# A change to a kernel

A Trainium2 kernel in raw Bass. Each change is traced through the code before it is run; then its result is given, and at the end why.

## The inputs

From the reference program:

~~~python
kernel_name = 'mk_gnn_resnorm_d2_gnn_r16_c739b2'
~~~

The reference program's inputs, by name, type and shape:

~~~text
x: float32 [6250, 256]
src: int32 [100000]
dst: int32 [100000]
edge_attr_64: float32 [100000, 64]
L0_gnn_W1: float32 [320, 256]
L0_gnn_b1: float32 [256]
L0_gnn_W2: float32 [256, 256]
L0_gnn_b2: float32 [256]
L0_gnn_Wg: float32 [320, 256]
L0_gnn_bg: float32 [256]
L0_gnn_gamma: float32 [256]
L0_gnn_beta: float32 [256]
L1_gnn_W: float32 [256, 256]
L1_gnn_b: float32 [256]
~~~

## The kernel

This version passes the check below. Parts that the changes do not touch are left out, as marked.

~~~python
import math
from contextlib import ExitStack
import numpy as np
import concourse.bass as bass
import concourse.mybir as mybir
P = 128
GROUP = 512
TILES = 4
STEP = 2 * TILES
HOP_SLOTS = 4
HOT_TURNS = 4
HOP_STEP = HOP_SLOTS * TILES
# ... lines 13 to 43 left out
def wait_count(engine, semaphore, count):
    if not isinstance(count, int) or count > 0:
        engine.wait_ge(semaphore, count)
class Dense:
    def __init__(self, nodes, edges, blocks):
# ... lines 49 to 53 left out
        self.runs = [(n, end, many, width) for (n, many, width), (end, *_) in zip(RUNS, RUNS[1:] + ((self.tiles,),))]
        self.units = [(n, many, width) for first, end, many, width in self.runs for n in range(first, end, many)]
        self.shared = sum(n < CARRY_FROM for n, _, _ in self.units)
        self.first, self.last, self.start, self.tile_start = [], [], [0], [0]
        for k in range(SEGMENTS):
            self.first.append(0 if k == 0 else min(u for u, (n, many, _) in enumerate(self.units)
                                                   if self.upper[n + many] >= self.span * k))
            self.last.append(max(u for u, (n, _, _) in enumerate(self.units) if self.lower[n] < self.span * (k + 1)))
# ... lines 62 to 67 left out
    def tiles_of_segment(self, k):
        n, many, _ = self.units[self.last[k]]
# ... lines 70 to 75 left out
    def tile_entries_of(self, e):
        k, (n, many, _) = self.segment(e), self.unit(e)
# ... lines 78 to 82 left out
    def pieces(self, k):
        tiles = self.tiles_of_segment(k)
        e = self.start[k]
        for first, end, many, _ in self.runs:
            first, end = max(first, tiles[0]), min(end, tiles[-1] + 1)
            if first < end:
                yield e, e + (end - first) // many, slice(first, end, many)
# ... lines 90 to 96 left out
    def touches(self, e):
        n, _, width = self.unit(e)
# ... lines 99 to 102 left out
    def banks_of(self, e):
        wide = self.unit(e)[2] * self.per_block > 512
        return [2 * (e % 2), 2 * (e % 2) + 1] if wide else [e % 4]
    def last_in_banks(self, e):
        return max([f for f in range(max(0, e - 6), e) if set(self.banks_of(f)) & set(self.banks_of(e))], default=-1)
    def tensor_cost(self, e):
        _, many, width = self.unit(e)
# ... lines 110 to 112 left out
    def turns(self, groups):
# ... lines 114 to 116 left out
        for _ in range(groups):
# ... lines 118 to 133 left out
def gnn_kernel(nc, x, src, dst, edge_attr, W1, b1, W2, b2, Wg, bg, gamma, beta, Wl, bl, out):
    N, H = x.shape
    E, DE = edge_attr.shape
    KC = H // P
    H2 = 2 * H
    NG = -(-E // GROUP)
# ... lines 140 to 142 left out
    OVERLAP = NG * GROUP - E
# ... lines 144 to 148 left out
    assert KC * P == H and 2 * DE == P and NG % HOP_SLOTS == 0 and R <= P and OVERLAP < GROUP
# ... lines 150 to 156 left out
    entry_of = [e for e in range(NE) for _ in tile_entries[e]]
    DR = DENSE // 2
    SPARSE = NG - DENSE
    WIDEST = max(width for _, _, width in RUNS)
    PITCH = plan.span + WIDEST
    assert DENSE % 2 == 0 and (RUN + 1) * P < 2048 and plan.first[0] == 0 and SHARED < plan.first[1]
    assert all((end - first) % many == 0 for first, end, many, _ in plan.runs)
    assert all(w * NB <= 512 or w % 2 == 0 and w * NB <= 1024 for _, _, w in RUNS)
# ... lines 165 to 168 left out
    w_l_saved = nc.dram_tensor("w_l_saved", (P, KC * H), F32, kind="Internal").ap()
    counts_saved = nc.dram_tensor("counts_saved", (NM - BLOCKS, P, NB, P), F16, kind="Internal").ap()
    with ExitStack() as ctx:
# ... lines 172 to 175 left out
        banks = ctx.enter_context(nc.psum_tensor("banks", [P, 8, 512], F32))
# ... lines 177 to 179 left out
        def at(name, offset, shape, dt=F32):
            return nc.alloc_sbuf_tensor_at(name, shape, dt, offset=arena_at + offset).ap()
        x3_room = at("x3_room", 0, [P, NB * H])
        EDGE_AT = 50176
        w_e_hi = at("w_e_hi", EDGE_AT, [P, H2], F32R)
        w_e_lo = at("w_e_lo", EDGE_AT + 2048, [P, H2], F32R)
        w_2_hi = at("w_2_hi", EDGE_AT + 4096, [P, KC, H], F32R)
        w_2_lo = at("w_2_lo", EDGE_AT + 6144, [P, KC, H], F32R)
        bias_in = at("bias_in", EDGE_AT + 8192, [P, H2])
        bias_core = at("bias_core", 111232, [P, H])
        ea = at("ea", EDGE_AT + 12288, [P, 2, TILES, DE])
        ea_turned_sb = at("ea_turned_sb", EDGE_AT + 14336, [P, 2, GROUP], F32R)
        gate = [at("gate0", EDGE_AT + 18432, [P, TILES, H]), at("gate1", 107136, [P, TILES, H])]
        x_turned_sb = at("x_turned_sb", EDGE_AT + 22528, [P, 2, KC, P])
        HIDDEN_HI_AT = ((75264, 77312), (EDGE_AT + 22528, EDGE_AT + 8192))
        HIDDEN_LO_AT = ((79360, 81408), (EDGE_AT + 10240, 99968))
        hidden_hi, hidden_lo = ([[at(f"{name}{s}{k}", places[s][k], [P, GROUP], F32R) for k in range(KC)] for s in range(2)]
                                for name, places in (("hidden_hi", HIDDEN_HI_AT), ("hidden_lo", HIDDEN_LO_AT)))
# ... lines 198 to 204 stand in the diff
        def scratch(name, k, dt=F32):
            return at(name, 75264 + k * ROW if k < 3 else 99904 + (k - 3) * ROW, [P, ND], dt)
        src_i, low_i, high_i = (scratch(n, k, I32) for k, n in enumerate(("src_i", "low_i", "high_i")))
        dst_c, high_c, min_c, span_c, dense_a = (scratch(n, k + 3) for k, n in enumerate(
            ("dst_c", "high_c", "min_c", "span_c", "dense_a")))
        dense_b, dense_v, dense_n = (scratch(n, k) for k, n in enumerate(("dense_b", "dense_v", "dense_n")))
        assert 75264 + 3 * ROW <= 83456 and 91712 + 4 * NB * WIDEST <= 99904
        parts = at("parts", 0, [P, NB, H2], F16)
        counts = at("counts", EDGE_AT, [P, NB, PITCH], F16)
# ... lines 214 to 217 left out
        h_turned_sb = at("h_turned_sb", LAST_AT + 14336, [P, 2, KC, P])
        w_l_turned = at("w_l_turned", LAST_CODES, [P, KC, H])
# ... lines 220 to 224 left out
        (last_scale, last_mean, last_less, last_shift, less_top, sums, lse) = (
            at(n, 115072 + 224 * k, [P, NB]) for k, n in enumerate(
                ("last_scale", "last_mean", "last_less", "last_shift", "less_top", "sums", "lse")))
        NODE_AT, CODES_AT, CODE_ROOM = 102016, 102784, 1824
        assert 91712 + STEP * HP * 4 <= 99968 and NODE_AT + 608 + 8 * CHUNK <= CODES_AT and KC == 2
        assert EDGE_AT + NB * PITCH * 2 <= NODE_AT and LAST_AT + 16384 <= CODES_AT + 1568
        codes_at = [CODES_AT + CODE_ROOM * n for n in range(CODES)]
        codes = [at(f"codes{n}", where, [P, NB * WIDEST], F16) for n, where in enumerate(codes_at)]
        low_hot = [at(f"low_hot{n}", where + 1568, [P, P], F16) for n, where in enumerate(codes_at)]
# ... lines 234 to 249 left out
        ident = sb("ident", [P, P])
        ones = sb("ones", [P, P])
        iota = sb("iota", [P, P])
        wide = sb("wide", [P, NB * WIDEST], F16)
# ... lines 254 to 257 left out
        pair = 2 * GROUP
# ... lines 259 to 293 left out
        gathered = sb("gathered", [P, 2, TILES, H2])
        start_room = gathered[:, :, :, :].rearrange("p s j n -> p (s j n)")
        w_e = start_room[:, 0:H2]
        w_l = start_room[:, H2:H2 + KC * H].rearrange("p (k n) -> p k n", k=KC)
        w_2 = start_room[:, 2 * H2:3 * H2].rearrange("p (k n) -> p k n", k=KC)
        w_l_store = start_room[:, 3 * H2:3 * H2 + KC * H]
# ... lines 300 to 302 left out
        stats = at("stats", NODE_AT, [P, 2, CHUNK, 6])
        moments = at("moments", NODE_AT + 352, [P, 2, CHUNK, 2])
        squares = at("squares", NODE_AT + 480, [P, 2, CHUNK])
        guess = at("guess", NODE_AT + 544, [P, 2, CHUNK])
        term = at("term", NODE_AT + 608, [P, 2, CHUNK])
        deviation = at("deviation", 106880, [P, 2, 2, CHUNK])
        shift = at("shift", 106880 + 128, [P, 2, CHUNK])
        w_x = room[:, 0:KC * H2].rearrange("p (k n) -> p k n", k=KC)
        msg = room[:, 0:STEP * H].rearrange("p (u n) -> p u n", u=STEP)
        names = """rows_loaded wx_loaded setup_loaded consts_ready iota_made agg_cleared rows_made tables_turned
# ... lines 313 to 319 stand in the diff
        slow_begun part_free
        codes_ready column_cleared built strip_ready evac_done column_added
        far_signed far_free far_ready far_spread far_hot far_gathered far_copied
        h_turned h_ready logits_done logit_rows logit_top expd y_added y_stats y_moments lse_ready
        y_deviation y_shift y_ready_act y_ready_dve""".split()
        S = {n: sem(n) for n in names}
        for c in range(NC):
            S[f"x_loaded{c}"] = sem(f"x_loaded{c}")
            S[f"x3_moved{c}"] = sem(f"x3_moved{c}")
            S[f"scaled{c}"] = sem(f"scaled{c}")
        for k in range(2):
            for n in ("hot_ready scattered agg_added slow_hot slow_scattered slow_added multiplied dense_half "
                      "dense_added part_upper part_ready").split():
                S[f"h{k}_{n}"] = sem(f"h{k}_{n}")
            for n in ("p_gathered", "ea_loaded", "hop_stored", "y_stored"):
# ... lines 335 to 348 left out
                step(g // 2, g % 2)
            with engine.Fori(1, R - 3) as i:
                for s in range(2):
                    step(i, s)
            for g in range(NG - 6, last):
                step(g // 2, g % 2)
        def msg_of(table, s, half):
            return table[:, TILES * s + 2 * half:TILES * s + 2 * half + 2, 0:H]
        def at_group(stage, i, s, lag):
# ... lines 358 to 363 stand in the diff
            rows = table[:, w:w + 1, 0:columns] if isinstance(w, int) else table[:, ds(w, 1), 0:columns]
            return rows.rearrange("p a n -> p (a n)")
        HOP_PAIRS = (2 * PAIRED - DENSE) // 2
        assert 0 < 2 * HOP_PAIRS <= SPARSE
        def add_of(turn):
            return turn // 2 if turn < 2 * HOP_PAIRS else turn - HOP_PAIRS
        def opens_bank(turn):
            return turn == 0 or add_of(turn) != add_of(turn - 1)
        def closes_bank(turn):
# ... lines 373 to 383 left out
        def chunk_pieces(c):
            first = CHUNK * c
            whole = CHUNK - (c == NC - 1)
            pieces = [(slice(P * first, P * (first + whole)), slice(0, P), slice(first, first + whole))]
            if whole < CHUNK:
                pieces.append((slice(P * (NB - 1), N), slice(0, TAIL), slice(NB - 1, NB)))
            return pieces
        def whole_rows(c):
            return slice(P * CHUNK * c, P * CHUNK * (c + 1))
        def chunk_copies(c):
            return len(chunk_pieces(c))
        complete = [2 * math.ceil((math.ceil(E * math.sqrt(P * CHUNK * (c + 1) / N) / GROUP) + MARGIN) / 2)
# ... lines 396 to 430 left out
        def dense_until(c):
            return max([i + 1 for i, m in enumerate(late_blocks) if m // CHUNK == c], default=0)
# ... lines 433 to 456 left out
        def at_chunk(stage, half, lag, first=0):
# ... lines 458 to 496 left out
        def _(sp):
            def load_rows(to, of):
                sp.dma_start(to, of).then_inc(S["rows_loaded"], 16)
            def load_x(c):
                for rows, parts_of, tiles in chunk_pieces(c):
                    sp.dma_start(agg[parts_of, tiles, 0:H], by_block(x, rows)).then_inc(S[f"x_loaded{c}"], 16)
            pairs = 2 * GROUP
            main, full = EDGE_ROWS * pairs, (R - 1) * pairs
            for rows, index in ((dst_rows, dst), (src_rows, src)):
                load_rows(rows[0:EDGE_ROWS, :, :], index[0:main].rearrange("(r s e) -> r s e", s=2, e=GROUP))
                load_rows(rows[EDGE_ROWS:R - 1, :, :], index[main:full].rearrange("(r s e) -> r s e", s=2, e=GROUP))
                load_rows(rows[R - 1:R, 0, :], index[full:full + GROUP].rearrange("(r e) -> r e", r=1))
                load_rows(rows[R - 1:R, 1, :], index[E - GROUP:E].rearrange("(r e) -> r e", r=1))
            for c in range(NC - 1):
                load_x(c)
            sp.wait_ge(S["agg_cleared"], 1)
            load_x(NC - 1)
            sp.wait_ge(S["w_copied"], 1)
            sp.dma_start(w_l_saved, w_l_store).then_inc(S["w_l_stored"], 16)
            sp.wait_ge(S["fits_known"], 1)
            sp.wait_ge(S["agg_cleared"], 2)
            for c in range(NC):
                for rows, parts_of, tiles in chunk_pieces(c):
# ... lines 520 to 526 stand in the diff
                else:
                    rows = edge_attr[ds(GROUP * g, GROUP), :]
                sp.dma_start(ea[:, s, :, :], rows.rearrange("(p j) d -> p j d", j=TILES)).then_inc(
                    S[f"ea_loaded{s}"], 16)
            def store_parts(k, c):
                sp.wait_ge(S[f"h{k}_part_ready"], parts_until(k, c))
                for rows, parts_of, tiles in chunk_pieces(c):
                    sp.dma_start(by_block(hop_table[k], rows), parts[parts_of, tiles, :]).then_inc(S[f"hop_stored{k}"], 16)
            def keep_x3(c):
                sp.wait_ge(S["node_rows"], rows_until(c))
                if c == NC - 1:
                    sp.wait_ge(S["node_work"], NODE_END - OWN_ROWS)
                sp.dma_start(by_block(x3_saved, whole_rows(c)), x3[:, CHUNK * c:CHUNK * (c + 1), :]).then_inc(
                    S[f"x3_moved{c}"], 16)
            def load_edges(first, last):
                with sp.Fori(first, last) as i:
                    for s in range(2):
                        load_ea(i, s)
            in_order = sp.value_load(fits[0:1, 0:1], min_val=0, max_val=1)
            with sp.If(in_order):
# ... lines 547 to 565 left out
            with sp.Else():
# ... lines 567 to 575 left out
            for m in range(KEPT_BLOCKS):
                j = m % BLOCKS
                sp.wait_ge(S["evac_done"], plan.complete(m) + 1)
                sp.wait_ge(S["column_added"], added(plan.complete(m) + 1))
                sp.dma_start(counts_saved[m], counts[:, 0:NB, P * j:P * (j + 1)]).then_inc(S[f"counts_kept{j}"], 16)
            for c in in_turn:
                store_parts(1, c)
            def load_x3(q):
                c = LAST[q]
                sp.wait_ge(S[f"x3_moved{c}"], 16 * (chunk_copies(c) + KEPT))
                if q < NC - 1:
                    wait_count(sp, S[f"y_stored{q % 2}"], 16 * (q // 2))
                else:
                    sp.wait_ge(S["h1_multiplied"], NM)
                sp.dma_start(last_rows(q), by_block(x3_saved, whole_rows(c))).then_inc(S[f"x3_moved{c}"], 16)
            sp.wait_ge(S["h0_multiplied"], NM)
            sp.wait_ge(S["w_l_stored"], 16)
            sp.dma_start(w_l_turned.rearrange("p k n -> p (k n)"), w_l_saved).then_inc(S["final_loaded"], 16)
            sp.dma_start(bias_l, bl.partition_broadcast(P)).then_inc(S["final_loaded"], 16)
            for kept in range(BLOCKS):
                sp.wait_ge(S[f"counts_kept{kept}"], 16 * (KEPT_BLOCKS // BLOCKS))
            loaded = 0
            for i in range(KEPT_BLOCKS):
                if i == 0:
                    sp.wait_ge(S["part_free"], NC)
                elif i < RING:
                    sp.wait_ge(S["h1_multiplied"], BLOCKS)
                else:
# ... lines 604 to 606 left out
                    sp.wait_ge(S["h1_multiplied"], BLOCKS + i - RING + 1)
                wait_count(sp, S[f"counts_back{i % RING}"], 16 * (i // RING))
                sp.dma_start(ring[:, i % RING, :, :], counts_saved[late_blocks[BLOCKS + i]]).then_inc(
# ... lines 610 to 614 left out
            for j in range(RING):
                sp.wait_ge(S[f"counts_back{j}"], 16 * len(range(j, KEPT_BLOCKS, RING)))
            for q in range(loaded, NC):
                load_x3(q)
            for s in range(2):
                sp.wait_ge(S[f"y_stored{s}"], 16 * sum(chunk_copies(LAST[q]) for q in range(s, NC, 2)))
        @block.gpsimd
        def _(pool):
            nc.gpsimd.memset(agg[:, NB - 1, :], 0.0).then_inc(S["agg_cleared"], 1)
            nc.gpsimd.memset(ident[:, :], 0.0).then_inc(S["iota_made"], 1)
            nc.gpsimd.iota(iota_i, pattern=[[1, P]], base=0, channel_multiplier=0).then_inc(S["iota_made"], 1)
            nc.gpsimd.iota(block_i, pattern=[[-P, NB]], base=0, channel_multiplier=0).then_inc(S["iota_made"], 1)
            nc.gpsimd.iota(place_i[:, :], pattern=[[1, 1]], base=0, channel_multiplier=1).then_inc(S["iota_made"], 1)
            nc.gpsimd.iota(wide_i, pattern=[[1, NB * WIDEST]], base=0, channel_multiplier=0).then_inc(
                S["iota_made"], 1)
            pool.wait_ge(S["iota_made"], 5)
            nc.gpsimd.affine_select(out=ident[:, :], in_=ident[:, :], compare_op=ALU.not_equal, fill=1.0, base=0,
# ... lines 632 to 638 left out
            if OVERLAP:
                for table in (1, 2):
                    rows = index_rows[0:R, table, 1, :]
                    nc.gpsimd.affine_select(
                        out=rows, in_=rows, compare_op=ALU.is_ge, fill=-1.0, base=(R - 1) * 2 * GROUP - OVERLAP,
                        pattern=[[1, GROUP]], channel_multiplier=-2 * GROUP).then_inc(S["pool_masked"], 1)
# ... lines 645 to 654 left out
            def add_beta(c):
# ... lines 656 to 658 left out
                nc.gpsimd.tensor_tensor(tiles, tiles, beta_all.unsqueeze(1).to_broadcast([P, CHUNK, H]),
# ... lines 660 to 666 left out
            def lower_msg(g):
                pool.wait_ge(S["msg_upper"], 2 * g + 1)
                nc.gpsimd.tensor_tensor(msg_of(msg_lo, g % 2, 0), msg_of(msg, g % 2, 0), msg_of(msg_hi, g % 2, 0).bitcast(F32),
                                        ALU.subtract).then_inc(S["msg_split0"], 1)
            for g in range(NG):
                if g >= 4:
                    lower_msg(g - 4)
                gather(p_table, gathered, 2, 0, "p_gathered", (("hidden_product", KC), ("gate_seeded", 2)), g)
# ... lines 675 to 683 left out
        def _(pe):
            pe.wait_ge(S["consts_ready"], 2)
            def turn_x(t):
# ... lines 687 to 691 left out
                for k in range(KC):
                    last = nc.tensor.transpose(banks[:, t % 2, k * P:(k + 1) * P],
                                               agg[:, t, k * P:(k + 1) * P], ident[:, :])
                last.then_inc(S["xa_turned"], 1)
            def product_x(t):
                pe.wait_ge(S["xa_ready"], t + 1)
                wait_count(pe, S["p_ready"], t - 1)
                for k in range(KC):
                    last = nc.tensor.matmul(banks[:, 2 + t % 2, :], x_turned_sb[:, t % 2, k, :], w_x[:, k, :],
                                            start=k == 0, stop=k == KC - 1)
                last.then_inc(S["p_product"], 1)
            def turn_table(table):
# ... lines 704 to 708 left out
                for s in range(2):
                    for j in range(TILES):
                        last = nc.tensor.transpose(banks[:, 6 + s, j * R:(j + 1) * R],
                                                   index_rows[0:R, table, s, j:GROUP:TILES], ident[0:R, 0:R])
                last.then_inc(S["tables_turned"], 1)
            def turn_dense():
                pe.wait_ge(S["tables_copied"], 3)
                for bank, table in ((6, 0), (7, 2)):
                    for n in range(STEP):
                        last = nc.tensor.transpose(
                            banks[:, bank, n * DR:(n + 1) * DR],
                            index_rows[0:DR, table, n // TILES, n % TILES * P:(n % TILES + 1) * P], ident[0:DR, 0:DR])
                last.then_inc(S["dense_turned"], 1)
            def spread_bases():
# ... lines 723 to 725 left out
                nc.tensor.transpose(banks[0:1, 4, 2 * P:2 * P + R], span_max[0:R, :], ident[0:R, 0:R]).then_inc(
# ... lines 727 to 733 left out
            def turn_w():
                pe.wait_ge(S["setup_loaded"], 16 * SETUP_LOADS)
                for o in range(KC):
                    for k in range(KC):
                        at = (k * KC + o) * P
                        last = nc.tensor.transpose(banks[:, 5, at:at + P], w_l[:, o, k * P:(k + 1) * P], ident[:, :])
# ... lines 740 to 751 left out
                    turn_w()
                if t >= 1:
                    product_x(t - 1)
            pe.wait_ge(S["p_ready"], NB)
            pe.wait_ge(S["w_copied"], 1)
            pe.wait_ge(S["tables_copied"], 3)
            pe.wait_ge(S["fits_known"], 1)
            pe.wait_ge(S["w_split"], 2)
            for bank in range(2, 6):
# ... lines 761 to 771 stand in the diff
                pe.wait_ge(S[f"p_gathered{s}"], 16 * TILES * (turn + 1))
                for k in range(KC):
                    columns = slice(k * P, (k + 1) * P)
                    wait_count(pe, S["hidden_ready"], 2 * g + k - 1)
# ... lines 776 to 789 stand in the diff
            def core_product(turn, s, g):
                pe.wait_ge(S["hidden_ready"], KC * (g + 1))
# ... lines 792 to 798 stand in the diff
                                                    start=False, stop=n == len(products) - 1, skip_group_check=True)
                    last.then_inc(S["core_done"], 1)
            def scatter(turn, s, g):
                pe.wait_ge(S["hot_ready"], g + 1)
                opens, closes = not (in_pair(g) and s), not (in_pair(g) and not s)
                if opens:
                    wait_count(pe, S["agg_added"], adds_until(g))
                for j in range(TILES):
                    u = TILES * s + j
                    if j % 2 == 0:
# ... lines 809 to 829 left out
            def edge_steps(scatter_stage, looped):
                def step(i, s):
                    at_group(core_product, i, s, 0)
                    at_group(hidden_product, i, s, 2)
                    at_group(gate_product, i, s, 2)
                    at_group(scatter_stage, i, s, -1)
                    at_group(turn_ea, i, s, 4)
# ... lines 837 to 841 left out
            def build(e):
                of = plan.banks_of(e)
                wait_count(pe, S["evac_done"], plan.last_in_banks(e) + 1)
                for a in tile_entries[e]:
                    code, low, columns = codes_of(a)
                    each = columns // len(of)
# ... lines 848 to 850 left out
                    for n, bank in enumerate(of):
# ... lines 852 to 858 left out
            with pe.If(in_order):
                edge_steps(scatter, False)
                pe.wait_ge(S["hidden_ready"], KC * NG)
# ... lines 862 to 918 left out
            def turn_h(n):
# ... lines 920 to 924 left out
                for k in range(KC):
                    last = nc.tensor.transpose(banks[:, turn_bank(n), k * P:(k + 1) * P],
                                               agg[:, tile_of(n), k * P:(k + 1) * P], ident[:, :])
                last.then_inc(S["h_turned"], 1)
            def logits(n):
# ... lines 930 to 933 left out
                for k in range(KC):
                    last = nc.tensor.matmul(banks[:, logit_bank(n), 0:H], h_turned_sb[:, n % 2, k, :],
                                            w_l_turned[:, k, :], start=k == 0, stop=k == KC - 1)
# ... lines 937 to 984 left out
            def scatter_everywhere(k, g, spread_by, rows_of):
                pe.sem_inc(S["slow_begun"], 1)
                with pe.Fori(0, NB) as w:
                    pe.wait_ge(S[f"h{k}_slow_hot"], g * NB + w + 1)
                    for j in range(TILES):
                        of = rows_of(j)
                        for n, rows in enumerate(of):
# ... lines 992 to 1029 left out
        def _(act):
            def load(to, of, done):
                act.dma_start(to, of).then_inc(S[done], 16)
            for n, w in enumerate((W1, Wg)):
                cols = slice(n * H, (n + 1) * H)
# ... lines 1035 to 1037 left out
            for n, w in enumerate((W1, Wg)):
                cols = slice(n * H, (n + 1) * H)
                load(w_e[0:DE, cols], w[H:H + DE, :], "setup_loaded")
                load(w_e[DE:P, cols], w[H:H + DE, :], "setup_loaded")
# ... lines 1042 to 1044 left out
            for to, of in ((gamma_all, gamma), (beta_all, beta)):
                load(to, of.partition_broadcast(P), "setup_loaded")
            def copy_x(t):
                act.wait_ge(S["xa_turned"], t + 1)
                wait_count(act, S["p_product"], t - 1)
                nc.scalar.copy(x_turned_sb[:, t % 2, :, :].rearrange("p k n -> p (k n)"),
                               banks[:, t % 2, 0:H]).then_inc(S["xa_ready"], 1)
            def store_p(t):
                act.wait_ge(S["p_ready"], t + 1)
                count = P if t < NB - 1 else TAIL
                act.dma_start(p_table[P * t:P * t + count, :], p_t[0:count, t % P_SLOTS, :]).then_inc(
                    S[f"p_stored{t % P_SLOTS}"], 16)
            for t in range(NB + 2):
                if t < NB:
# ... lines 1059 to 1072 stand in the diff
                        wait_count(act, S["core_done"], 2 * (g - 1))
                    act.wait_ge(S["hidden_product"], 2 * g + k + 1)
                    nc.scalar.activation(hidden_hi[s][k], banks[:, k, :], ACT.Relu).then_inc(S["hidden_upper"], 1)
                return stage
            def upper_msg(half):
                def stage(turn, s, g):
                    act.wait_ge(S["msg_ready"], 2 * g + half + 1)
                    nc.scalar.copy(msg_of(msg_hi, s, half), msg_of(msg, s, half)).then_inc(S["msg_upper"], 1)
                return stage
            def seed_core(turn, s, g):
                for half in range(2):
                    wait_count(act, S["msg_ready"], 2 * g + half - 1)
                    nc.scalar.copy(banks[:, 4 + half, :].rearrange("p (j n) -> p j n", j=2),
                                   bias_core.unsqueeze(1).to_broadcast([P, 2, H])).then_inc(S["core_seeded"], 1)
# ... lines 1087 to 1093 left out
            def seed_gate(turn, s, g):
                act.wait_ge(S[f"p_gathered{s}"], 16 * TILES * (turn + 1))
                for half in range(2):
                    wait_count(act, S["gate_ready"], 2 * g + half - 1)
                    nc.scalar.copy(banks[:, 2 + half, :].rearrange("p (j n) -> p j n", j=2),
                                   gathered[:, s, 2 * half:2 * half + 2, H:H2]).then_inc(S["gate_seeded"], 1)
# ... lines 1100 to 1110 left out
                first = OWN_ROWS if c == NC - 1 else 0
                for j in range(first, CHUNK):
                    normed_row(c, j)
                for j in range(first, CHUNK):
                    scaled_row(c, j)
            def node_rows_at(g):
                for c in range(NC - 2):
                    j = g - begins[c + 1]
                    if 0 <= j < CHUNK:
                        normed_row(c, j)
# ... lines 1121 to 1128 stand in the diff
                at_group(upper_msg(0), i, s, 0)
                at_group(upper_hidden(0), i, s, 2)
                at_group(upper_msg(1), i, s, 0)
                at_group(upper_hidden(1), i, s, 2)
                at_group(seed_core, i, s, 1)
                at_group(open_gate, i, s, 2)
            def upper_rows(c):
                tiles = slice(CHUNK * c, CHUNK * (c + 1))
                act.wait_ge(S["node_scaled"], rows_until(c))
# ... lines 1138 to 1142 left out
            def upper_hop_rows(c):
                tiles = slice(CHUNK * c, CHUNK * (c + 1))
# ... lines 1145 to 1152 left out
            def load_bases(first):
                if first < NE:
                    _, values = nc.values_load_multi_w_load_instructions(
                        code_base_i[0:1, first:min(first + BASES, NE)], engines=[mybir.EngineType.Activation], min_val=0,
                        max_val=plan.span, skip_runtime_bounds_check_because="VectorE clamps code_base to 0 to plan.span")
                    coming.extend(values)
            def evacuate(e):
# ... lines 1160 to 1164 left out
                if shared:
                    wait_count(act, S["column_added"], e - STRIPS + 1)
                    nc.scalar.copy(strips[:, e % STRIPS, :], banks[:, plan.banks_of(e)[0], 0:NB]).then_inc(
# ... lines 1168 to 1177 left out
                nc.scalar.copy(in_blocks_of(e, coming.pop(0) + shared, width - shared), product_of(e, int(shared))).then_inc(
                    S["evac_done"], 1)
            def copy_h(n):
                act.wait_ge(S["h_turned"], n + 1)
                wait_count(act, S["logits_done"], n - 1)
                nc.scalar.copy(h_turned_sb[:, n % 2, :, :].rearrange("p k n -> p (k n)"),
# ... lines 1184 to 1189 left out
            def roots(q):
                of = slice(CHUNK * q, CHUNK * (q + 1))
# ... lines 1192 to 1246 left out
        def _(dve):
# ... lines 1248 to 1255 left out
            nc.vector.tensor_copy(iota[:, :], iota_i)
            nc.vector.tensor_copy(wide[:, :], wide_i)
# ... lines 1258 to 1267 left out
            nc.vector.tensor_tensor(tile_span[0:R, :], tile_top[0:R, :], tile_min[0:R, :], ALU.subtract)
# ... lines 1269 to 1272 left out
            then(nc.vector.tensor_tensor(span_f[0:R, :], top_f[0:R, :], base_f[0:R, :], ALU.subtract))
            nc.vector.tensor_reduce(span_max[0:R, :], span_f[0:R, :], AX.X, ALU.max).then_inc(S["rows_made"], 1)
            dve.wait_ge(S["consts_ready"], 1)
            for s in range(2):
                last = nc.vector.tensor_scalar(base_rows[0:R, s, :], ident[0:R, 0:R], base_f[0:R, s:s + 1], None, ALU.mult)
            last.then_inc(S["base_spread"], 1)
            for of, to in ((tile_min, min_rows), (tile_span, span_rows)):
                last = nc.vector.tensor_tensor(to[0:DR, :, :], ident[0:DR, 0:DR].unsqueeze(1).to_broadcast([DR, STEP, DR]),
                                               of[0:DR, :].unsqueeze(2).to_broadcast([DR, STEP, DR]), ALU.mult)
# ... lines 1282 to 1313 left out
            def prepare_codes():
# ... lines 1315 to 1319 left out
                for first, end, many, _ in plan.runs:
                    if many > 1:
                        of_unit = min_c[:, first:end].rearrange("p (u j) -> p u j", j=many)
                        then(nc.vector.tensor_copy(of_unit[:, :, 1:many], of_unit[:, :, 0:1].to_broadcast(
                            [P, (end - first) // many, many - 1])))
            def code_segment(k):
                of = plan.tiles_of_segment(k)
                tiles, ours = slice(of[0], of[-1] + 1), slice(plan.tile_start[k], plan.tile_start[k + 1])
# ... lines 1328 to 1330 left out
                for e, end, firsts in plan.pieces(k):
                    nc.vector.tensor_scalar(code_base[:, e:end], min_c[:, firsts], start, 0.0, ALU.subtract, ALU.max)
# ... lines 1333 to 1335 left out
                then(nc.vector.tensor_tensor(code, dst_c[:, tiles], base, ALU.subtract))
# ... lines 1337 to 1357 left out
            def check_positions():
                then(nc.vector.memset(bad, 0.0))
                for lag, op in ((-SLACK, ALU.is_lt), (SLACK, ALU.is_gt)):
# ... lines 1361 to 1365 left out
                    if lag < 0:
                        then(nc.vector.tensor_tensor(expected, least, some, ALU.subtract))
            def check_spans():
                then(nc.vector.tensor_tensor(some, least, spans, ALU.add))
                for first, end, many, width in plan.runs:
                    of = tile_no[:, 0:(end - first) // many]
                    then(nc.vector.tensor_tensor(of, some[:, first + many - 1:end:many], least[:, first:end:many], ALU.subtract))
# ... lines 1373 to 1375 left out
                before, after = slice(CARRY_FROM - 2, ND - 2), slice(CARRY_FROM, ND)
                then(nc.vector.tensor_tensor(tile_no[:, before], some[:, before], least[:, after], ALU.subtract))
                accuse(CARRY_FROM - 2, ND - 2, tile_no[:, before], 0.0, ALU.is_ge)
                then(nc.vector.tensor_tensor(some[:, 0:ND - 1], some[:, 0:ND - 1], least[:, 1:ND], ALU.subtract))
                accuse(0, ND - 1, some[:, 0:ND - 1], 0.0, ALU.is_gt)
            def check_steps():
                for first, end, many, width in plan.runs:
                    count = (end - first) // many - (end == ND)
                    of = some[:, 0:count]
                    then(nc.vector.tensor_tensor(of, least[:, first + many:first + many * count + 1:many],
                                                 least[:, first:first + many * count:many], ALU.subtract))
                    accuse(0, count, of, width, ALU.is_ge)
                then(nc.vector.tensor_tensor(some[:, 0:ND - RUN], least[:, RUN:ND], least[:, 0:ND - RUN], ALU.subtract))
                accuse(0, ND - RUN, some[:, 0:ND - RUN], 0.0, ALU.is_le)
            def decide():
# ... lines 1391 to 1396 left out
                for k in range(SEGMENTS):
                    for e, end, firsts in plan.pieces(k):
                        nc.vector.tensor_scalar(some[:, e:end], expected[:, firsts], plan.span * float(k), 0.0, ALU.subtract,
# ... lines 1400 to 1425 left out
            def split_weights():
                dve.wait_ge(S["setup_loaded"], 16 * SETUP_LOADS)
                then(nc.vector.tensor_copy(w_e_hi[:, :], w_e[:, :]))
                nc.vector.tensor_tensor(w_e_lo[:, :], w_e[:, :], w_e_hi[:, :].bitcast(F32), ALU.subtract).then_inc(
                    S["w_split"], 1)
                then(nc.vector.tensor_copy(w_2_hi[:, :, :], w_2))
                nc.vector.tensor_tensor(w_2_lo[:, :, :], w_2, w_2_hi[:, :, :].bitcast(F32), ALU.subtract).then_inc(
# ... lines 1433 to 1461 left out
                    code_segment((t - CHUNK - 15) // 2)
                if t == CHUNK + 15 + 2 * SEGMENTS:
                    finish_codes()
                    mark_covered()
                    decide()
                bias_p(t)
            for s in range(P_SLOTS):
                dve.wait_ge(S[f"p_stored{s}"], 16 * -(-(NB - s) // P_SLOTS))
            dve.wait_ge(S["p_product"], NB)
# ... lines 1471 to 1479 stand in the diff
                    nc.vector.scalar_tensor_tensor(out=hidden_lo[s][k], in0=banks[:, k, :], scalar=0.0,
                                                   in1=hidden_hi[s][k].bitcast(F32), op0=ALU.max,
                                                   op1=ALU.subtract).then_inc(S["hidden_ready"], 1)
                return stage
            def message(turn, s, g):
                wait_count(dve, S["scattered"], g - 1)
                for half in range(2):
                    dve.wait_ge(S["core_done"], 2 * g + half + 1)
                    dve.wait_ge(S["gate_ready"], 2 * g + half + 1)
                    nc.vector.tensor_tensor(msg_of(msg, s, half), banks[:, 4 + half, :].rearrange("p (j n) -> p j n", j=2),
                                            gate[s][:, 2 * half:2 * half + 2, :], ALU.mult).then_inc(S["msg_ready"], 1)
            def lower_msg(turn, s, g):
                dve.wait_ge(S["msg_upper"], 2 * g + 2)
                nc.vector.tensor_tensor(msg_of(msg_lo, s, 1), msg_of(msg, s, 1), msg_of(msg_hi, s, 1).bitcast(F32),
                                        ALU.subtract).then_inc(S["msg_split1"], 1)
            def one_hot(turn, s, g):
# ... lines 1496 to 1502 stand in the diff
                if in_pair(g):
                    if s == 0:
                        return
                    s, g, end = 0, g - 1, g + 1
                else:
                    end = g + 1
                at = base_row[0:1, s, turn:turn + 1] if isinstance(turn, int) else base_row[0:1, s, ds(turn, 1)]
                row = dve.value_load(at, min_val=0, max_val=NB - 1)
                dve.wait_ge(S["scattered"], end)
# ... lines 1512 to 1517 left out
            def add_anywhere(turn, s, g):
                with dve.Fori(0, NB) as w:
                    dve.wait_ge(S["slow_added"], g * NB + w + 1)
                    for j in range(TILES):
                        last = nc.vector.tensor_scalar(hot[:, TILES * s + j, :], iota[:, :], column(dst_t, TILES * g + j),
                                                       column(block_starts, w), ALU.subtract, ALU.is_equal)
                    last.then_inc(S["slow_hot"], 1)
                    dve.wait_ge(S["slow_scattered"], g * NB + w + 1)
                    where = block_of(agg, w, HD)
                    nc.vector.tensor_tensor(where, where, banks[:, 6, 0:HD], ALU.add).then_inc(S["slow_added"], 1)
                dve.wait_ge(S["slow_added"], (g + 1) * NB + 1)
                dve.sem_inc(S["agg_added"], 1)
# ... lines 1530 to 1536 stand in the diff
            def worked(c, q):
                dve.wait_ge(S["node_work"], NODE_PIECES * c + q + 1)
            def newton(c, q, first, table, of):
                n = q - first
                worked(c, q - 1)
                if n == 0:
                    return nc.vector.tensor_single_scalar(term[:, 0:of, :].bitcast(I32), table.bitcast(I32), 1,
                                                          ALU.arith_shift_right)
                if n == 1:
                    return nc.vector.tensor_scalar(guess[:, 0:of, :].bitcast(I32), term[:, 0:of, :].bitcast(I32), -1.0,
# ... lines 1547 to 1554 left out
                to = deviation[:, c % 2, 0:of, :] if n == 10 else guess[:, 0:of, :]
                return nc.vector.scalar_tensor_tensor(out=to, in0=term[:, 0:of, :], scalar=1.5, in1=guess[:, 0:of, :],
                                                      op0=ALU.add, op1=ALU.mult)
            def node_piece(c, q):
                L = CHUNK
                n, j = q // L, q % L
                tiles = slice(L * c, L * (c + 1))
# ... lines 1562 to 1579 left out
                if n == 0:
                    rows = agg[:, L * c + j, 0:H]
                    return nc.vector.scalar_tensor_tensor(out=rows, in0=rows, scalar=moments[:, 0, j, 0:1], in1=gamma_all,
                                                          op0=ALU.subtract, op1=ALU.mult)
# ... lines 1584 to 1618 left out
            def lower_rows(k, c, tiles):
                dve.wait_ge(S[f"h{k}_part_upper"], parts_until(k, c))
                nc.vector.scalar_tensor_tensor(out=parts[:, tiles, H:H2], in0=agg[:, tiles, 0:H], scalar=UPPER,
                                               in1=parts[:, tiles, 0:H], op0=ALU.mult, op1=ALU.subtract).then_inc(
                    S[f"h{k}_part_ready"], tiles.stop - tiles.start)
            def lower_chunk(k, c):
                lower_rows(k, c, slice(CHUNK * c, CHUNK * (c + 1)))
            def node_in_edges(g, place_in):
# ... lines 1627 to 1633 left out
                for c in range(EARLY):
                    tile = 6 * (g - lower_at[c]) + place_in
                    if 0 <= tile < CHUNK:
                        lower_rows(0, c, slice(CHUNK * c + tile, CHUNK * c + tile + 1))
            def step_in_order(i, s):
                known = isinstance(i, int)
                def node_work_at(place_in):
                    if known:
                        node_in_edges(2 * i + s, place_in)
# ... lines 1643 to 1649 stand in the diff
                node_work_at(2)
                at_group(lower_hidden(0), i, s, 2)
                at_group(lower_hidden(1), i, s, 2)
                node_work_at(3)
                node_work_at(4)
                node_work_at(5)
            first_of = {}
            def make_codes(a):
                if a >= NA:
# ... lines 1659 to 1663 left out
                code, low, columns = codes_of(a)
                wait_count(dve, S["built"], a - CODES + 2)
                nc.vector.tensor_scalar(low[:, :], wide[:, 0:P], low_c[:, n:n + 1], None, ALU.is_equal)
                u = e - SHARED
                if a == tile_entries[e][0] and u >= 0 and u % CARRIES == 0:
                    many = min(CARRIES, NE - e)
                    nc.vector.tensor_tensor(carry[:, u // CARRIES % 2, 0:many, :],
                                            wide[:, 0:NB].unsqueeze(1).to_broadcast([P, many, NB]),
                                            carry_c[:, u:u + many].unsqueeze(2).to_broadcast([P, many, NB]), ALU.is_equal)
                nc.vector.tensor_scalar(code[:, 0:columns], wide[:, 0:columns], code_c[:, a:a + 1], None,
# ... lines 1674 to 1691 left out
            def hot_hop(k, turn):
# ... lines 1693 to 1697 left out
                nc.vector.tensor_tensor(hot_half[:, first:first + TILES, :],
                                        wide[:, 0:P].unsqueeze(1).to_broadcast([P, TILES, P]),
                                        lo_t[:, t:t + TILES].unsqueeze(2).to_broadcast([P, TILES, P]),
# ... lines 1701 to 1715 left out
            def add_dense(k, i):
# ... lines 1717 to 1719 left out
                for half, done in ((0, "dense_half"), (1, "dense_added")):
# ... lines 1721 to 1726 left out
                    last.then_inc(S[f"h{k}_{done}"], 1)
# ... lines 1728 to 1753 left out
            def finish(q):
                of, rows = slice(CHUNK * q, CHUNK * (q + 1)), last_rows(q)
                dve.wait_ge(S["lse_ready"], q + 1)
                then(nc.vector.tensor_tensor(last_less[:, of], less_top[:, of], lse[:, of], ALU.subtract))
                then(nc.vector.tensor_tensor(last_mean[:, of], last_moments[:, of, 0], last_less[:, of], ALU.add))
                nc.vector.tensor_tensor(last_less[:, of], last_less[:, of], last_mean[:, of], ALU.subtract)
# ... lines 1760 to 1841 left out
            def gather_far(k, g):
                far = hot[:, TILES, :]
                for j in range(TILES):
# ... lines 1845 to 1847 left out
                    nc.vector.tensor_scalar(far, ident[:, :], -1.0, None, ALU.mult).then_inc(S["far_signed"], 1)
# ... lines 1849 to 1863 left out
            def add_everywhere(k, g, spread_by, scale):
                hop_of = f"h{k}_"
                dve.sem_inc(S["slow_begun"], 1)
                with dve.Fori(0, NB) as w:
                    dve.wait_ge(S[hop_of + "slow_added"], g * NB + w + 1)
                    for j in range(TILES):
                        last = nc.vector.tensor_scalar(spread_by[:, j, :], iota[:, :], column(dst_t, TILES * g + j),
                                                       column(block_starts, w), ALU.subtract, ALU.is_equal)
# ... lines 1872 to 1947 left out
~~~

## The check

Each version is built for the chip and then run in the instruction-level simulator with its race detector on. The run must end, and the outputs must be finite and agree with the reference within bounds. A version can fail by a data race, a semaphore race, a deadlock, NaN or inf, wrong values, a read of memory that it has not written, or a refusal by the build. The simulator fills memory that was never written with NaN and refuses most reads of bytes that still belong to an earlier tile.

## Change 1, to the kernel above

~~~diff
--- before.py
+++ after.py
@@ -198,7 +198,6 @@
         room = at("room", 83456, [P, STEP * HP])
         msg_lo = at("msg_lo", 83456, [P, STEP, H], F32R)
         msg_hi = at("msg_hi", 91712, [P, STEP, HP], F32R)
-        ea_split = at("ea_split", 102784, [P, 2, TILES, 2, DE], F32R)
         p_t = at("p_t", 91712, [P, P_SLOTS, H2])
         wide_i = at("wide_i", 91712, [P, NB * WIDEST], I32)
         ROW = 4 * ND
@@ -313,7 +312,7 @@
         tables_copied w_turned w_copied w_split base_spread base_turned fits_known pool_masked self_dve
         dense_turned dense_copied min_spread min_turned beta_added
         xa_turned xa_ready p_product p_ready banks_opened
-        ea_rounded ea_split ea_turned ea_ready hidden_product hidden_upper hidden_ready
+        ea_turned ea_upper ea_ready hidden_product hidden_upper hidden_ready
         gate_product gate_seeded gate_ready core_seeded core_done msg_ready msg_upper msg_split0 msg_split1 hot_ready scattered agg_added
         slow_hot slow_scattered slow_added
         node_work node_rows node_scaled dinv_squared counts_cleared w_l_stored final_loaded
@@ -358,6 +357,9 @@
             turn, slot = i + (s + lag) // 2, (s + lag) % 2
             if not isinstance(turn, int) or 0 <= 2 * turn + slot < NG:
                 stage(turn, slot, 2 * turn + slot)
+        def turned_at(j):
+            return slice((j % 2 * 2 + j // 2) * P, (j % 2 * 2 + j // 2 + 1) * P)
+        raw_halves = ((slice(0, DE), slice(0, 2 * P), slice(DE, P)), (slice(DE, P), slice(2 * P, GROUP), slice(0, DE)))
         def column(table, t):
             return table[:, t:t + 1] if isinstance(t, int) else table[:, ds(t, 1)]
         def block_of(table, w, columns):
@@ -520,7 +522,7 @@
                     sp.dma_start(x3[parts_of, tiles, :], by_block(x, rows)).then_inc(S[f"x3_moved{c}"], 16)
             def load_ea(i, s):
                 g = 2 * i + s
-                wait_count(sp, S["ea_split"], g - 1)
+                wait_count(sp, S["ea_turned"], g - 1)
                 if isinstance(g, int):
                     e0 = min(GROUP * g, E - GROUP)
                     rows = edge_attr[e0:e0 + GROUP, :]
@@ -761,11 +763,10 @@
                 last = nc.tensor.matmul(banks[:, bank, :], ident[:, :], bias_in[:, :], start=True, stop=True)
             last.then_inc(S["banks_opened"], 1)
             def turn_ea(turn, s, g):
-                pe.wait_ge(S["ea_split"], g + 1)
-                wait_count(pe, S["ea_ready"], g)
-                for j in range(TILES):
-                    last = nc.tensor.transpose(banks[:, 7, j * P:(j + 1) * P],
-                                               ea_split[:, s, j, :, :].bitcast(F32).rearrange("p b d -> p (b d)"), ident[:, :])
+                pe.wait_ge(S[f"ea_loaded{s}"], 16 * (turn + 1))
+                wait_count(pe, S["ea_ready"], g - 1)
+                for j in range(TILES // 2):
+                    last = nc.tensor.transpose(banks[:, 7, (2 * s + j) * P:(2 * s + j + 1) * P], ea[:, s, 2 * j:2 * j + 2, :].rearrange("p b d -> p (b d)"), ident[:, :])
                 last.then_inc(S["ea_turned"], 1)
             def hidden_product(turn, s, g):
                 pe.wait_ge(S["ea_ready"], g + 1)
@@ -776,14 +777,14 @@
                     nc.tensor.matmul(banks[:, k, :], w_e_hi[:, columns], ea_turned_sb[:, s, :], start=True, stop=False)
                     nc.tensor.matmul(banks[:, k, :], w_e_lo[:, columns], ea_turned_sb[:, s, :], start=False, stop=False)
                     for j in range(TILES):
-                        last = nc.tensor.matmul(banks[:, k, j * P:(j + 1) * P], gathered[:, s, j, columns], ident[:, :],
+                        last = nc.tensor.matmul(banks[:, k, turned_at(j)], gathered[:, s, j, columns], ident[:, :],
                                                 start=False, stop=j == TILES - 1, is_transpose=True)
                     last.then_inc(S["hidden_product"], 1)
             def gate_product(turn, s, g):
                 for half in range(2):
                     pe.wait_ge(S["gate_seeded"], 2 * g + half + 1)
                     for j in range(2 * half, 2 * half + 2):
-                        to, lhs = banks[:, 2 + half, j % 2 * H:(j % 2 + 1) * H], ea_turned_sb[:, s, j * P:(j + 1) * P]
+                        to, lhs = banks[:, 2 + half, j % 2 * H:(j % 2 + 1) * H], ea_turned_sb[:, s, turned_at(j)]
                         nc.tensor.matmul(to, lhs, w_e_hi[:, H:H2], start=False, stop=False, skip_group_check=True)
                         last = nc.tensor.matmul(to, lhs, w_e_lo[:, H:H2], start=False, stop=True, skip_group_check=True)
                     last.then_inc(S["gate_product"], 1)
@@ -792,7 +793,7 @@
                 for half in range(2):
                     pe.wait_ge(S["core_seeded"], 2 * g + half + 1)
                     for j in range(2 * half, 2 * half + 2):
-                        products = [(a[s][k][:, j * P:(j + 1) * P], b[:, k, :]) for k in range(KC)
+                        products = [(a[s][k][:, turned_at(j)], b[:, k, :]) for k in range(KC)
                                     for a, b in ((hidden_hi, w_2_hi), (hidden_hi, w_2_lo), (hidden_lo, w_2_hi))]
                         for n, (lhs, rhs) in enumerate(products):
                             last = nc.tensor.matmul(banks[:, 4 + half, j % 2 * H:(j % 2 + 1) * H], lhs, rhs,
@@ -1059,14 +1060,12 @@
                     copy_x(t)
                 if t >= 2:
                     store_p(t - 2)
-            def round_ea(turn, s, g):
-                act.wait_ge(S[f"ea_loaded{s}"], 16 * (turn + 1))
-                wait_count(act, S["ea_turned"], g - 1)
-                nc.scalar.copy(ea_split[:, s, :, 0, :], ea[:, s, :, :]).then_inc(S["ea_rounded"], 1)
-            def copy_ea(turn, s, g):
+            def upper_ea(turn, s, g):
                 act.wait_ge(S["ea_turned"], g + 1)
                 wait_count(act, S["gate_product"], 2 * (g - 1))
-                nc.scalar.copy(ea_turned_sb[:, s, :], banks[:, 7, :]).then_inc(S["ea_ready"], 1)
+                for rows, columns, _ in raw_halves:
+                    nc.scalar.copy(ea_turned_sb[rows, s, columns], banks[rows, 7, 2 * P * s:2 * P * (s + 1)]).then_inc(
+                        S["ea_upper"], 1)
             def upper_hidden(k):
                 def stage(turn, s, g):
                     if k == 0:
@@ -1121,8 +1120,7 @@
                     if 1 <= j <= CHUNK:
                         scaled_row(c, j - 1)
             def step(i, s, in_order=True):
-                at_group(copy_ea, i, s, 3)
-                at_group(round_ea, i, s, 5)
+                at_group(upper_ea, i, s, 3)
                 if in_order and isinstance(i, int):
                     node_rows_at(2 * i + s)
                 at_group(seed_gate, i, s, 2)
@@ -1471,9 +1469,11 @@
             dve.wait_ge(S["agg_cleared"], 4)
             nc.vector.tensor_copy(msg_hi[:, :, H:HP], ones[:, 0:2 * STEP].rearrange("p (u n) -> p u n", u=STEP))
             def lower_ea(turn, s, g):
-                dve.wait_ge(S["ea_rounded"], g + 1)
-                nc.vector.tensor_tensor(ea_split[:, s, :, 1, :], ea[:, s, :, :], ea_split[:, s, :, 0, :].bitcast(F32),
-                                        ALU.subtract).then_inc(S["ea_split"], 1)
+                for half, (rows, columns, others) in enumerate(raw_halves):
+                    dve.wait_ge(S["ea_upper"], 2 * g + half + 1)
+                    last = nc.vector.tensor_tensor(ea_turned_sb[others, s, columns], banks[rows, 7, 2 * P * s:2 * P * (s + 1)],
+                                                   ea_turned_sb[rows, s, columns].bitcast(F32), ALU.subtract)
+                last.then_inc(S["ea_ready"], 1)
             def lower_hidden(k):
                 def stage(turn, s, g):
                     dve.wait_ge(S["hidden_upper"], 2 * g + k + 1)
@@ -1496,7 +1496,7 @@
                 wait_count(dve, S["scattered"], g - 1)
                 columns = (lo_t[:, TILES * g:TILES * (g + 1)] if isinstance(g, int) else lo_t[:, ds(TILES * g, TILES)])
                 nc.vector.tensor_tensor(hot_window[:, TILES * s:TILES * (s + 1), :],
-                                        iota[:, :].unsqueeze(1).to_broadcast([P, TILES, P]),
+                                        wide[:, 0:P].unsqueeze(1).to_broadcast([P, TILES, P]),
                                         columns.unsqueeze(2).to_broadcast([P, TILES, P]),
                                         ALU.is_equal).then_inc(S["hot_ready"], 1)
             def add_window(turn, s, g):
@@ -1530,7 +1530,7 @@
             def step_anywhere(i, s):
                 at_group(add_anywhere, i, s, -2)
                 at_group(lower_msg, i, s, -1)
-                at_group(lower_ea, i, s, 5)
+                at_group(lower_ea, i, s, 3)
                 at_group(message, i, s, 0)
                 at_group(lower_hidden(0), i, s, 2)
                 at_group(lower_hidden(1), i, s, 2)
@@ -1643,7 +1643,7 @@
                 at_group(add_window, i, s, -2)
                 at_group(lower_msg, i, s, -1)
                 node_work_at(0)
-                at_group(lower_ea, i, s, 5)
+                at_group(lower_ea, i, s, 3)
                 node_work_at(1)
                 at_group(message, i, s, 0)
                 at_group(one_hot, i, s, 0)
~~~

### Trace

1. The hunks in order.
- `ea_split` (SBUF 102784) is removed.
- Semaphores `ea_rounded` and `ea_split` go, `ea_upper` is added.
- `turned_at(j)` and `raw_halves` are added.
- `load_ea` now waits on `ea_turned` >= g-1.
- `turn_ea` transposes `ea` directly, two transposes into half s of bank 7. It waits on `ea_loaded{s}` and `ea_ready` >= g-1.
- `hidden_product`, `gate_product` and `core_product` index columns by `turned_at(j)`.
- `round_ea` and `copy_ea` become `upper_ea`: two ScalarE copies from bank 7 to `ea_turned_sb`, each incrementing `ea_upper`, at lag 3.
- `lower_ea`: two VectorE subtractions reading bank 7 and `ea_turned_sb`. The last increments `ea_ready`. The lag goes from 5 to 3.
- `one_hot` reads `wide[:, 0:P]` in place of `iota`.

2. Shapes and layout. The assert `2 * DE == P` gives DE = 64. `ea[:, s, 2*j:2*j+2, :]` flattens to [128, 128]. Slot s fills columns 256s to 256s+256 of bank 7. Block j holds tile 2j on partitions 0-63 and tile 2j+1 on partitions 64-127.
- The first raw half copies rows 0-63 (tiles 0, 2) to columns 0:256 of `ea_turned_sb`.
- The second copies rows 64-127 (tiles 1, 3) to columns 256:512.
- The column order is therefore tiles 0, 2, 1, 3, and `turned_at` gives 0→0, 1→256, 2→128, 3→384. These match.
- Lower parts go to the opposite 64 rows. `w_e[0:DE]` and `w_e[DE:P]` are both loaded from `w[H:H + DE, :]`, so swapping upper and lower rows leaves the contraction unchanged.
- All four quarters of `ea_turned_sb[:, s, :]` are written, two by ScalarE and two by VectorE.

The arithmetic is consistent.

3. Operand legality in `lower_ea`. One input is in PSUM and one in SBUF, both starting on `rows`. The output starts on `others`, partition 64 or 0. The Trainium skill page "VectorE: DVE Perf Modes" states the NCC_IBIR297 refusal and the quadrant hang for two SBUF inputs with different starts. Here there is one SBUF input, so neither condition is met. That page's model lets the output start in a quadrant of its own. Nothing printed points to a refusal.

4. Reload of `ea`. The load of group g overwrites slot s, which was last read by the transposes of group g-2. `ea_turned` reaches g-1 when group g-2's last transpose completes, and matmuls complete in program order. For g = 0 and 1, `wait_count` skips the wait. For g = 2 it needs 1, which is group 0. ScalarE and VectorE no longer read `ea`, so the waits removed with `round_ea` protected nothing that remains. The line `wait_count(sp, S["ea_turned"], g - 1)` closes this.

5. Overwrite of `ea_turned_sb` slot s. `upper_ea` keeps `wait_count(act, S["gate_product"], 2 * (g - 1))`, which covers both gate halves of group g-2. TensorE issues `hidden_product` before `gate_product` in the step, so it is covered too. VectorE's writes follow through `ea_upper`. Its earlier reads of that slot precede `ea_ready` = g-1, which `turn_ea(g)` awaits before `ea_turned` = g+1. The chain holds.

6. Bank 7 between ScalarE and VectorE within one group. The values are traced for g = 0.
- The first copy reads partitions 0-63 and raises `ea_upper` to 1.
- VectorE's first subtraction then reads partitions 0-63, while the second copy reads partitions 64-127. These are different quadrants.
- The second subtraction awaits `ea_upper` >= 2.

The Trainium skill page "PSUM — Partial Sum Buffer" says different quadrants of one bank may be accessed together, so this pair is allowed on the chip.

7. Bank 7, TensorE against the readers of the previous group. The old line was `wait_count(pe, S["ea_ready"], g)`: the copy of group g-1 had finished before any transpose into bank 7. The new line is `wait_count(pe, S["ea_ready"], g - 1)`, which covers only group g-2, the previous user of the same columns. Does another line order `turn_ea(g)` after the readers of group g-1, who use the other half of the same bank?
- With n = 2i+s, the TensorE step issues `core_product(n)`, `hidden_product(n+2)`, `gate_product(n+2)`, the scatter of n-1, and `turn_ea(n+4)`.
- `hidden_product(n+2)` waits for `ea_ready` >= n+3. With g = n+4 that is g-1, the same count as in `turn_ea`.
- Group g-1 = n+3 is first awaited by `hidden_product(n+3)` in the next step, after `turn_ea(n+4)` has been issued.

8. Could an indirect wait cover it? ScalarE's step n opens with `upper_ea(n+3)`, then `seed_gate(n+2)`. `gate_product(n+2)` waits for `gate_seeded`, which that later ScalarE instruction raises. In a middle trip the ScalarE reads of group n+3 are thus issued ahead of an awaited instruction on a strict FIFO queue, which plausibly covers them.

VectorE's step n runs `add_window(n-2)`, `lower_msg(n-1)`, `lower_ea(n+3)`, `message(n)`. The printed TensorE waits in step n on VectorE semaphores are:
- `hidden_ready` for group n, raised at VectorE step n-2, and for group n+1, raised at step n-1.
- `hot_ready` >= n, raised at step n-1.
- `agg_added` for earlier groups, at the latest from `add_window(n-2)`.

All of these precede `lower_ea(n+3)` in VectorE's stream. The wait inside `scatter` under `if j % 2 == 0` is left out. The printed semaphore names for that stage come from `lower_msg(n-1)` or earlier, also ahead of `lower_ea(n+3)`. No printed wait reaches it.

9. The pair with real numbers.
- First trips: `turn_ea(0)` writes columns 0:256 and raises `ea_turned` to 1. `upper_ea(0)` starts reading bank 7. `turn_ea(1)` has count 0, so its `ea_ready` wait is skipped, and it needs only `ea_loaded1` >= 16. It writes columns 256:512 on all 128 partitions while ScalarE and then VectorE read columns 0:256.
- Middle trip, n = 10: `turn_ea(14)` needs `ea_ready` >= 13 and writes columns 0:256. `lower_ea(13)`, which raises the count to 14, reads columns 256:512.
- Last group: `turn_ea(NG-1)` stands in the same relation to `lower_ea(NG-2)`.

The same PSUM page states that a TensorE write and a ScalarE or VectorE read in one bank and quadrant collide even on disjoint columns, and that the guard must be by bank and quadrant. A [128, 128] transpose writes all four quadrants. This is an unordered bank conflict.

10. Deadlock and semaphore counts. `ea_upper` has one producer at two increments per group, matching `2 * g + half + 1`. `ea_ready` has one producer at one increment per group. `lower_ea(n+3)` depends on `turn_ea(n+3)` from TensorE step n-1, whose waits all lie in earlier steps. No cycle forms.

11. `one_hot`. `wide` is F16, written at setup by `nc.vector.tensor_copy(wide[:, :], wide_i)` from an iota 0, 1, 2, and so on. Values 0 to 127 are exact in F16 and equal those of `iota`. Both SBUF inputs start at partition 0. The comparison result is unchanged.

12. Weighing. Layout, counts, SBUF reuse and values hold. The fault found is the relaxed wait in `turn_ea`, which leaves transposes into bank 7 unordered against the reads of the neighbouring group's half. It is present from groups 0 and 1 on, and in every trip after. A refusal of the cross-quadrant output would come earlier, but no stated rule supports one. The forecast is a data race in the form of a PSUM bank conflict on bank 7.

Verdict before the run: it fails with a data race (chance of passing: 14 in 100).

### Result

The version failed with a data race.

~~~text
PsumBankConflict: PSUM bank conflict (core 0): Activation READ(banks) and the earlier PE WRITE(banks) both use PSUM bank 7, partitions 0-31, and nothing orders them: the earlier instruction is PE instruction #252 and engine Activation is only synchronized with PE instructions through #250.
Prior Instruction I-6143 :  PE Matmult out=[dt.float32@banks_set+3968:[[4096, 128], [1, 128]]] in=[dt.float32@ident_set:[[128, 128], [1, 128]], dt.float32@ea_56_set+384:[[512, 128], [1, 128]]] start_tensor_calc=True stop_tensor_calc=True is_transpose=True tile_size=(128, 128) tile_position=(0, 0)  update:S[ea_turned]++1
Current Instruction I-27986 : ACT TensorCopy wait:S[ea_turned]>=1 out=[dt.float32r@ea_turned_sb_57_set:[[1024, 64], [1, 256]]] in=[dt.float32@banks_set+3584:[[4096, 64], [1, 256]]]  update:S[ea_upper]++1
~~~

## Trying a fix

Step 7, with step 9's first trips: PE #252 is the second transpose of `turn_ea(1)` (3968 = 7·512 + 384), and the Activation read at 3584 is `upper_ea(0)`, synchronized only through #250. Awaiting `ea_ready` >= g guards the whole bank.

~~~diff
--- before.py
+++ after.py
@@ -765,5 +765,5 @@
             def turn_ea(turn, s, g):
                 pe.wait_ge(S[f"ea_loaded{s}"], 16 * (turn + 1))
-                wait_count(pe, S["ea_ready"], g - 1)
+                wait_count(pe, S["ea_ready"], g)
                 for j in range(TILES // 2):
                     last = nc.tensor.transpose(banks[:, 7, (2 * s + j) * P:(2 * s + j + 1) * P], ea[:, s, 2 * j:2 * j + 2, :].rearrange("p b d -> p (b d)"), ident[:, :])
~~~

Count g is reached when `lower_ea(g-1)` ends, after both ScalarE copies, so every neighbouring bank 7 read precedes the transposes. The new cycle risk looks small: in step n, `lower_ea(n+3)` needs `turn_ea(n+3)` and `gate_product(n+1)` from TensorE step n-1. Left-out node work stands ahead of it on VectorE. A refusal of the output on the opposite partitions, or another race further on, remains possible. Chance of passing: 84 in 100.

The patched version passed the check.

The pass confirms that count `g` orders the transposes of `turn_ea(g)` behind both engines' reads for group g-1, without a deadlock; the patched version was not run on a chip. It cures the fault with one line. It gives up the overlap of those transposes with those reads, so the two column halves of bank 7 no longer act as a double buffer. The rest of the change stays and passed together with this line; no other hunk was tested alone.

## Why change 1 failed

The deciding rule is on the Trainium skill page "PSUM — Partial Sum Buffer": accesses by two engines conflict per bank × quadrant, even on disjoint columns. Before the change, `wait_count(pe, S["ea_ready"], g)` kept the transposes behind the previous group's copy.

A chip is harmed too: by that page, such accesses overlapping in time raise `PSUM_COLLISION`, and the reader mostly gets wrong data.

The trace in hindsight. Steps 7 and 9 decided the case and hold: the relaxed count, and group 1's transposes against group 0's ScalarE read.

Step 8 rested on left-out lines: `adds_until` and the wait under `if j % 2 == 0`. The middle-trip pair against `lower_ea` (steps 8, 9, 12) was not shown by a run, since the message reports only the first pair. The restored wait covers it as well. The list of VectorE waits in step 8 is incomplete: it omits `ea_ready` >= n+3 in `hidden_product(n+2)`, which step 7 gives. `lower_ea(n+2)` raises that count, ahead of `lower_ea(n+3)`, so the conclusion of step 8 does not change. Step 11 did not have the dtype of `lo_t` printed.

The patched version keeps the cross-quadrant output (step 3), the split-quadrant reads (step 6) and `wide` (step 11), and it passed. This settles them for the build and the simulator only.

To carry over. When a change double-buffers inside one PSUM bank by columns and relaxes the producer's wait by one group, check the TensorE write against the readers of the other half, and reads of the two halves by different engines against each other, starting with the first trips, where a count of 0 skips the wait. The unit of conflict is bank × quadrant, not the address.
